# A change to a kernel

A Trainium2 kernel in raw Bass. Each change is traced through the code before it is run; then its result is given, and at the end why.

## The inputs

From the reference program:

~~~python
kernel_name = 'mk_seq_postln_d1_jaxref_r8_d5901f'
_drawn_inputs = setup_inputs
def setup_inputs(seed: int=0):
    np.random.seed(seed)
    _w = jnp.asarray
    def _L0_attn_setup():
        import jax, jax.numpy as jnp
        import numpy as np
        import math
        B, T, C = (2, 256, 256)
        NH, L = (16, 128)
        key = jax.random.key(seed)
        ks = jax.random.split(key, 7)
        s = 0.02
        return {'x': jax.random.normal(ks[0], (B, T, C), dtype=jnp.float32), 'W_lat': jax.random.normal(ks[1], (C, L), dtype=jnp.float32) * s, 'b_lat': jnp.zeros((L,), dtype=jnp.float32), 'W_d': jax.random.normal(ks[2], (C, NH * L), dtype=jnp.float32) * s, 'b_d': jnp.zeros((NH * L,), dtype=jnp.float32), 'W_proj': jax.random.normal(ks[3], (NH * L, C), dtype=jnp.float32) * s, 'b_proj': jnp.zeros((C,), dtype=jnp.float32)}
    _L0_attn_in = _L0_attn_setup()
    def _L0_ffn_setup():
        import jax, jax.numpy as jnp
        import numpy as np
        B, S, D, DFF = (4, 512, 256, 1024)
        CAPACITY_FACTOR = 0.5
        K = int(CAPACITY_FACTOR * S)
        key = jax.random.key(seed)
        ks = jax.random.split(key, 5)
        hidden_states = jax.random.normal(ks[0], (B, S, D), dtype=jnp.float32)
        router_weight = jax.random.normal(ks[1], (D,), dtype=jnp.float32) * 0.02
        router_bias = jnp.zeros((1,), dtype=jnp.float32)
        w1 = jax.random.normal(ks[2], (D, DFF), dtype=jnp.float32) * (1.0 / np.sqrt(D))
        b1 = jnp.zeros((DFF,), dtype=jnp.float32)
        w2 = jax.random.normal(ks[3], (DFF, D), dtype=jnp.float32) * (1.0 / np.sqrt(DFF))
        b2 = jnp.zeros((D,), dtype=jnp.float32)
        return {'hidden_states': hidden_states, 'router_weight': router_weight, 'router_bias': router_bias, 'w1': w1, 'b1': b1, 'w2': w2, 'b2': b2}
    _L0_ffn_in = _L0_ffn_setup()
    _d = {'L0_attn_x': _L0_attn_in['x'], 'L0_attn_W_lat': _L0_attn_in['W_lat'], 'L0_attn_b_lat': _L0_attn_in['b_lat'], 'L0_attn_W_d': _L0_attn_in['W_d'], 'L0_attn_b_d': _L0_attn_in['b_d'], 'L0_attn_W_proj': _L0_attn_in['W_proj'], 'L0_attn_b_proj': _L0_attn_in['b_proj'], 'L0_ffn_router_weight': _L0_ffn_in['router_weight'], 'L0_ffn_router_bias': _L0_ffn_in['router_bias'], 'L0_ffn_w1': _L0_ffn_in['w1'], 'L0_ffn_b1': _L0_ffn_in['b1'], 'L0_ffn_w2': _L0_ffn_in['w2'], 'L0_ffn_b2': _L0_ffn_in['b2']}
    _x0 = _d['L0_attn_x']
    _d['L0_attn_x'] = jax.random.normal(jax.random.fold_in(jax.random.key(seed), 1), (2, 512, 256), dtype=_x0.dtype)
    del _x0
    return _d
def setup_inputs(seed=0):
    import zlib
    import numpy as np
    out = dict(_drawn_inputs(seed))
    spreads = {'L0_attn_b_lat': (0.0, 0.1),
     'L0_attn_b_d': (0.0, 2.0),
     'L0_attn_b_proj': (0.0, 0.1),
     'L0_ffn_b1': (0.0, 0.596),
     'L0_ffn_b2': (0.0, 0.411)}
    factors = {'L0_attn_W_d': 6.639}
    for name, (base, spread) in spreads.items():
        noise = np.random.default_rng([zlib.crc32(name.encode()), seed]).standard_normal(out[name].shape)
        drawn = base * np.exp(spread * noise) if base else spread * noise
        out[name] = jnp.asarray(drawn.astype(out[name].dtype))
    for name, factor in factors.items():
        out[name] = (out[name] * factor).astype(out[name].dtype)
    return out
~~~

## The kernel

This version passes the check below. Parts that the changes do not touch are left out, as marked.

~~~python
import math
from contextlib import ExitStack
import concourse.bass as bass
from concourse import mybir
F32 = mybir.dt.float32
F32R = mybir.dt.float32r
BF16 = mybir.dt.bfloat16
ACT = mybir.ActivationFunctionType
ALU = mybir.AluOpType
P = 128
BATCH, SEQ, DIM = 2, 512, 256
HEADS, LAT = 16, 128
FFN = 1024
KEEP = SEQ // 2
TILES = SEQ // P
CH = DIM // P
FCH = FFN // P
RCH = KEEP // P
UNITS = BATCH * HEADS
SCALE = 1.0 / math.sqrt(LAT)
EPS = 1e-5
# ... lines 22 to 29 stand in the diff
        def sb(name, shape, dt=F32, stack=top):
            return stack.enter_context(nc.sbuf_tensor(name, shape, dt))
        def sem(name):
            return top.enter_context(nc.semaphore(name))
        x1 = sb("x1", [P, BATCH * TILES, DIM])
        W2_AT = CH * FFN
        WF_COLS = W2_AT + FCH * DIM
        wf_raw = sb("wf_raw", [P, WF_COLS])
        wf_hi, wf_lo = (sb(n, [P, WF_COLS], F32R) for n in ("wf_hi", "wf_lo"))
        still = sb("still", [P, SEQ], BF16)
        ident = sb("ident", [P, P])
        ones_bf = sb("ones_bf", [P, 1], BF16)
        mask_row = sb("mask_row", [P, SEQ])
        earlier = sb("earlier", [P, P], BF16)
        iota_row = sb("iota_row", [P, KEEP])
        iota_col = sb("iota_col", [P, RCH])
        B_LAT, B_ONE, BIASES = HEADS, HEADS + 1, HEADS + 1 + FCH
        bias_rows = sb("bias_rows", [BIASES, P])
        bias_cols = sb("bias_cols", [P, BIASES])
        bproj_all = sb("bproj_all", [P, DIM])
        b2_all = sb("b2_all", [P, DIM])
        rw_all = sb("rw_all", [P, DIM])
        rb_all = sb("rb_all", [P, 1])
        zero = sb("zero", [P, 512])
        minus_half = sb("minus_half", [P, TILES])
        negmax = sb("negmax", [P, 2, TILES])
        sums = sb("sums", [P, 2, TILES])
        rinv = sb("rinv", [P, 2, TILES])
# ... lines 58 to 65 left out
        score_row = sb("score_row", [P, SEQ])
        beats = sb("beats", [P, TILES, SEQ], BF16)
        ties = sb("ties", [P, TILES, P], BF16)
        rank_row = sb("rank_row", [P, SEQ])
# ... lines 70 to 77 left out
        selT = sb("selT", [P, BATCH, RCH, SEQ], F32R)
        bank = [top.enter_context(nc.psum_tensor(f"bank{i}", [P, 512], F32)) for i in range(6)]
        ps_s3, ps_s2, ps_s10, ps_t0, ps_t1, ps_y = bank
        ps_q = ps_s3
        ps_out = top.enter_context(nc.psum_tensor("ps_out", [P, TILES, DIM], F32))
        def sems(name):
            return [sem(f"{name}{b}") for b in range(BATCH)]
        x_in = [[sem(f"x_in{b}_{half}") for half in range(2)] for b in range(BATCH)]
# ... lines 86 to 103 left out
        scores_ready, negmax_done, exp_done, rinv_done = (
            sem(n) for n in ("scores_ready", "negmax_done", "exp_done", "rinv_done"))
        norm_act, norm_dve = sem("norm_act"), sem("norm_dve")
        pt_ready, pt_last_done, pt_hi_done, pt_lo_done = (
            sem(n) for n in ("pt_ready", "pt_last_done", "pt_hi_done", "pt_lo_done"))
        y_ready, y_hi_done, y_lo_done = sem("y_ready"), sem("y_hi_done"), sem("y_lo_done")
# ... lines 110 to 126 left out
        def wait(eng, s, value):
            if not isinstance(value, int) or value > 0:
                eng.wait_ge(s, value)
# ... lines 130 to 133 left out
        xT_hi = [sb(f"xT_hi{b}", [P, CH, SEQ], F32R, att) for b in range(BATCH)]
        xT_lo = [sb(f"xT_lo{b}", [P, CH, SEQ], F32R, att) for b in range(BATCH)]
        kT = [sb(f"kT{b}", [P, SEQ], F32, att) for b in range(BATCH)]
        kT_hi = [sb(f"kT_hi{b}", [P, SEQ], F32R, att) for b in range(BATCH)]
        kT_lo = [sb(f"kT_lo{b}", [P, SEQ], F32R, att) for b in range(BATCH)]
        k_hi = [sb(f"k_hi{b}", [P, TILES - 1, LAT], F32R, att) for b in range(BATCH)]
        k_lo = [sb(f"k_lo{b}", [P, TILES - 1, LAT], F32R, att) for b in range(BATCH)]
        k_last = [sb(f"k_last{b}", [P, LAT], F32, att) for b in range(BATCH)]
        wd_raw = [sb(f"wd_raw{s}", [P, CH, LAT], F32, att) for s in range(2)]
        wd_hi = [sb(f"wd_hi{s}", [P, CH, LAT], F32R, att) for s in range(2)]
        wd_lo = [sb(f"wd_lo{s}", [P, CH, LAT], F32R, att) for s in range(2)]
        wp_raw = [sb(f"wp_raw{s}", [P, DIM], F32, att) for s in range(2)]
        wp_hi = [sb(f"wp_hi{s}", [P, DIM], F32R, att) for s in range(2)]
        wp_lo = [sb(f"wp_lo{s}", [P, DIM], F32R, att) for s in range(2)]
        qT_first = [sb(f"qT_first{s}", [P, P], F32, att) for s in range(2)]
        qT_hi = [sb(f"qT_hi{s}", [P, SEQ], F32R, att) for s in range(2)]
        qT_lo = [sb(f"qT_lo{s}", [P, SEQ], F32R, att) for s in range(2)]
        yT_hi, yT_lo = sb("yT_hi", [P, SEQ], F32R, att), sb("yT_lo", [P, SEQ], F32R, att)
        probs = [sb(f"probs{s}", [P, P_COLS], F32, att) for s in range(2)]
        pT_last = sb("pT_last", [P, P], F32, att)
        pT_hi, pT_lo = sb("pT_hi", [P, PT_COLS], F32R, att), sb("pT_lo", [P, PT_COLS], F32R, att)
        att.close()
        xs_hi = sb("xs_hi", [P, BATCH, CH, KEEP], F32R)
        xs_lo = sb("xs_lo", [P, BATCH, CH, KEEP], F32R)
        hid = sb("hid", [P, FCH, KEEP])
        gelu_first = sb("gelu_first", [P, 1])
        hid_hi = sb("hid_hi", [P, BATCH, FCH, KEEP], F32R)
        hid_lo = sb("hid_lo", [P, BATCH, FCH, KEEP], F32R)
        net_hi = sb("net_hi", [P, BATCH, RCH, DIM], F32R)
        net_lo = sb("net_lo", [P, BATCH, RCH, DIM], F32R)
# ... lines 164 to 172 stand in the diff
            def live(self, k):
                return 0 <= self.fixed + k < UNITS
            def batch(self, k):
                return (self.fixed + k) // HEADS
            def place(self, k):
                return (self.fixed + k) % 2
            def use(self, k):
                return self.turn + (self.fixed + k) // 2
            def head(self, k):
                return self.p + (k - self.batch(k) * HEADS)
        LOOPS = [(3, 5)]
        LAST = UNITS + 2
        def periods(eng, body):
            p = -1
            for first, times in LOOPS + [(LAST, 0)]:
                for q in range(p, first):
                    body(Period(q, q, 0))
                if times:
                    with eng.Fori(0, times) as i:
                        for q in range(first, first + 2):
                            body(Period(i * 2 + q, q, i))
                p = first + 2 * times
        WAKING, AWAKE = 6, 3
        CONSTS = 6
        AT_OUT = HEADS + 1
        (AT_STATS, AT_VARIANCE, AT_APPLY, AT_SCORE, AT_TURN, AT_COMPARE, AT_COMPARE_2, AT_RANK,
         AT_SELECT, AT_SELECT_T) = range(AT_OUT + 1, AT_OUT + 11)
        WF_PERIODS = range(13, 29)
# ... lines 201 to 203 left out
        hidden_banks = [ps_s10, ps_s3, ps_s2, ps_y]
# ... lines 205 to 208 left out
        def scatter_bank(b, j):
            if b:
                return (ps_t0, ps_t1, ps_s2, ps_s3)[j][:, 0:DIM]
            return (ps_t0, ps_t1)[j // 2][:, (j % 2) * DIM:(j % 2 + 1) * DIM]
# ... lines 213 to 218 left out
        def _(sp):
            wd = W_d.rearrange("(c p) n -> p c n", p=P)
            def load_wd(unit, place, head):
                wait(sp, wd_split, unit - 1)
                sp.dma_start(wd_raw[place][:], wd[:, :, bass.ds(head * LAT, LAT)]).then_inc(wd_in[place], 16)
            def load_wp(unit, place, head):
                wait(sp, wp_split, unit - 1)
                sp.dma_start(wp_raw[place][:], W_proj[bass.ds(head * LAT, LAT), :]).then_inc(wp_in[place], 16)
# ... lines 227 to 239 left out
            for dst, src in ((bproj_all, b_proj), (b2_all, b2), (rw_all, router_w), (rb_all, router_b)):
                n = src.shape[0]
                sp.dma_start(dst[:], src.rearrange("(a n) -> a n", a=1).broadcast_to([P, n])).then_inc(rows_in, 16)
            def period(at):
                if at.live(3) and at.fixed >= -1:
                    load_wd(at.p + 3, at.place(3), at.head(3))
                if at.live(0) and at.fixed >= 1:
                    load_wp(at.p, at.place(0), at.head(0))
# ... lines 248 to 254 left out
            for b, j0, j1 in STORES:
                sp.wait_ge(ln_done[b], TILES + j1)
                sp.dma_start(out[b, j0 * P:j1 * P].rearrange("(j p) d -> p j d", p=P),
                             x1[:, b * TILES + j0:b * TILES + j1, :]).then_inc(stored[b], 16)
# ... lines 259 to 261 left out
        def _(pe):
            def product(dst, left, right, first=True, last=True, check=False):
                (lh, ll), (rh, rl) = left, right
                pe.matmul(dst, lh, rh, start=first, stop=False, skip_group_check=check)
                pe.matmul(dst, lh, rl, start=False, stop=False, skip_group_check=check)
                return pe.matmul(dst, ll, rh, start=False, stop=last, skip_group_check=check)
            def turn_x(b):
                for half in range(2):
                    pe.wait_ge(x_in[b][half], 16)
                    for c in range(CH):
                        dst = (ps_t0, ps_t1)[c]
                        if b and half == 0:
                            pe.wait_ge(x_split, c + 1)
                        for j in range(2 * half, 2 * half + 2):
                            last = pe.transpose(dst[:, j * P:(j + 1) * P],
                                                x_nat[:, b * TILES + j, c * P:(c + 1) * P], ident[:, :])
                        if half:
                            last.then_inc(x_turned, 1)
            def project_k(b):
# ... lines 281 to 284 left out
                for c in range(CH):
                    pe.wait_ge(x_split, CH * b + c + 1)
                    last = product(ps_kT, (wlat_hi[:, c, :], wlat_lo[:, c, :]),
                                   (xT_hi[b][:, c, :], xT_lo[b][:, c, :]), c == 0, c == CH - 1)
                last.then_inc(kT_ready, 1)
            def turn_k(b):
# ... lines 291 to 293 left out
                for j in range(TILES):
                    last = pe.transpose(ps_k[:, j * P:(j + 1) * P], kT[b][:, j * P:(j + 1) * P], ident[:, :])
                last.then_inc(k_turned, 1)
            def keep_awake(times):
                for _ in range(times):
# ... lines 299 to 304 left out
            pe.transpose(ps_s2[:, 0:BIASES], bias_rows[:, :], ident[0:BIASES, 0:BIASES]).then_inc(bias_turned, 1)
# ... lines 306 to 308 left out
            for c in range(CH):
                last = product(ps_q[:, :], (wd_hi[0][:, c, :], wd_lo[0][:, c, :]),
                               (xT_hi[0][:, c, :], xT_lo[0][:, c, :]), c == 0, c == CH - 1)
            last.then_inc(q_ready, 1)
            turn_x(1)
            turn_k(0)
            pe.wait_ge(bias_done, 1)
            def scores(at, js):
                p, b, s = at.p, at.batch(0), at.place(0)
                if at.fixed == b * HEADS:
                    pe.wait_ge(kT_split, b + 1)
                    pe.wait_ge(kT_done, b + 1)
                for j in js:
                    n = (j + 1) * P
                    dst = score_bank[j]
                    if j == 3:
                        wait(pe, q_lo_done, p + 1)
                    if j:
                        wait(pe, negmax_done, p * 4 - {3: 3, 2: 2, 1: 0}[j])
                    t = slice(j * P, (j + 1) * P)
                    if j:
                        last = product(dst, (qT_hi[s][:, t], qT_lo[s][:, t]), (kT_hi[b][:, 0:n], kT_lo[b][:, 0:n]))
                    else:
                        wait(pe, q_first_done, p + 1)
                        last = pe.matmul(dst, qT_first[s][:, :], kT[b][:, 0:P], start=True, stop=True)
                    if j != 1:
                        last.then_inc(scores_ready, 1)
            def turn(at, n):
                p, s = at.p, at.place(-1)
# ... lines 338 to 354 stand in the diff
                wait(pe, wd_split, at.p + 2)
                wait(pe, negmax_done, at.p * 4 + 1)
                for c in range(CH):
                    last = product(ps_q[:, :], (wd_hi[s][:, c, :], wd_lo[s][:, c, :]),
                                   (xT_hi[b][:, c, :], xT_lo[b][:, c, :]), c == 0, c == CH - 1)
                last.then_inc(q_ready, 1)
            def project(at):
                b, s = at.batch(-2), at.place(-2)
                head = at.fixed - 2 - b * HEADS
                wait(pe, wp_split, at.p - 1)
                wait(pe, y_lo_done, at.p - 1)
                if head == 0:
                    if b:
                        pe.wait_ge(out_taken, 2 * b)
                    else:
                        pe.wait_ge(k_split, BATCH)
                        pe.wait_ge(kT_done, BATCH)
                        pe.wait_ge(kT_split, BATCH)
                for j in range(TILES):
                    t = slice(j * P, (j + 1) * P)
                    last = product(ps_out[:, j, :], (yT_hi[:, t], yT_lo[:, t]), (wp_hi[s][:, :], wp_lo[s][:, :]),
                                   head == 0 and j % 2 == 0, head == HEADS - 1, True)
                    if j == 1 and at.fixed == LAST - 1:
                        last.then_inc(proj_half, 1)
                last.then_inc(proj_done, 1)
            def values(at):
                p, b = at.p, at.batch(-1)
                if at.fixed - 1 == b * HEADS:
# ... lines 383 to 396 stand in the diff
                    last = pe.transpose(dst[:, j * P:(j + 1) * P], score[:, b, j:j + 1].to_broadcast([P, P]), ident[:, :])
                last.then_inc(score_turned[b], 1)
            def rank_cols(b, dst):
                pe.wait_ge(compared[b], 3 * TILES - 1)
                for j in range(TILES):
                    for i in range(TILES):
                        pe.matmul(dst[:, j:j + 1], beats[:, i, j * P:(j + 1) * P], ones_bf[:, 0:1],
                                  start=(i == 0), stop=False)
                    last = pe.matmul(dst[:, j:j + 1], ties[:, j, :], ones_bf[:, 0:1], start=False, stop=True)
                last.then_inc(rank_ready[b], 1)
            def rank_rows(b, dst):
                pe.wait_ge(rank_done[b], 1)
                for j in range(TILES):
                    last = pe.transpose(dst[:, j * P:(j + 1) * P], rank[:, j:j + 1].to_broadcast([P, P]), ident[:, :])
                last.then_inc(rank_row_ready[b], 1)
            def gather(b, tiles=range(TILES)):
                pe.wait_ge(x1_split[b], 2)
                pe.wait_ge(negmax_done, 4 * UNITS)
                if b:
                    pe.wait_ge(xs_split[0], CH)
                    pe.wait_ge(gelu_done[0], FCH)
                for j in tiles:
                    pe.wait_ge(sel_done[b], j + 1)
                    for c in range(CH):
                        t, cs = b * TILES + j, slice(c * P, (c + 1) * P)
                        pe.matmul(chosen_bank(c), x1_hi[:, t, cs], sel[:, t, :], start=(j == 0), stop=False,
                                  skip_group_check=True)
                        last = pe.matmul(chosen_bank(c), x1_lo[:, t, cs], sel[:, t, :], start=False,
                                         stop=(j == TILES - 1), skip_group_check=True)
                        if j == TILES - 1:
                            last.then_inc(gathered[b], 1)
            def hidden(b, fs):
                for f in fs:
# ... lines 430 to 438 left out
                    for c in range(CH):
                        w = slice(c * FFN + f * P, c * FFN + (f + 1) * P)
                        last = product(hidden_bank(f), (wf_hi[:, w], wf_lo[:, w]),
                                       (xs_hi[:, b, c, :], xs_lo[:, b, c, :]), c == 0, c == CH - 1)
                    last.then_inc(hid_ready[b], 1)
            def start_net():
# ... lines 445 to 447 left out
                for r in range(RCH):
                    for part in (b2_hi, b2_lo):
                        pe.matmul(ps_out[:, 2 * r:2 * r + 2, :], ones_row[:, :],
                                  part[:, :].unsqueeze(1).broadcast_to([1, BATCH, DIM]), start=part is b2_hi,
                                  stop=False, skip_group_check=True)
            def net_out(b, r, fs=range(FCH)):
                for f in fs:
                    if r == 0:
                        pe.wait_ge(hid_split[b], f + 1)
                    w = slice(W2_AT + f * DIM, W2_AT + (f + 1) * DIM)
                    t = slice(r * P, (r + 1) * P)
                    last = product(net_bank(b, r), (hid_hi[:, b, f, t], hid_lo[:, b, f, t]),
                                   (wf_hi[:, w], wf_lo[:, w]), False, f == FCH - 1, True)
                    if f == FCH - 1:
                        last.then_inc(net_ready[b], 1)
            def scatter(b):
# ... lines 464 to 470 left out
                for q in range(RCH):
                    pe.wait_ge(net_split[b], q + 1)
                    for j in range(TILES):
                        one = selT[:, b, q, j * P:(j + 1) * P]
                        dst, first = scatter_bank(b, j), q == 0 and (b > 0 or j % 2 == 0)
                        pe.matmul(dst, one, net_hi[:, b, q, :], start=first, stop=False, skip_group_check=True)
                        last = pe.matmul(dst, one, net_lo[:, b, q, :], start=False, stop=(q == RCH - 1),
                                         skip_group_check=True)
                        if q == RCH - 1 and (b or j % 2):
                            last.then_inc(scattered[b], 1)
            def period(at):
                if at.live(0):
# ... lines 483 to 487 left out
                if at.live(-1):
                    turn(at, 0)
                    turn(at, 1)
                if at.live(0):
                    scores(at, (1, 0))
                if at.live(1) and at.fixed >= 0:
                    queries(at)
                if at.live(1):
                    if at.live(-1):
# ... lines 497 to 499 left out
                    if at.live(-2):
                        project(at)
                else:
# ... lines 503 to 506 left out
                    if at.live(-2):
                        project(at)
                    if at.live(-1):
                        turn(at, 2)
                if at.live(-1):
                    values(at)
                if at.fixed in (AT_TURN, AT_SELECT, AT_RANK):
                    pe.wait_ge(pt_lo_done, at.p * 3 - 1)
                if at.fixed == AT_TURN:
                    turn_scores(0, ps_t1)
                if at.fixed == AT_RANK:
                    rank_cols(0, ps_t1)
                if at.fixed == AT_SELECT:
                    rank_rows(0, ps_t1)
# ... lines 521 to 525 left out
            turn_scores(1, ps_t0)
# ... lines 527 to 529 left out
            rank_cols(1, ps_t0)
            rank_rows(1, ps_t1)
# ... lines 532 to 538 left out
        def _(act):
            def split_queries(k, place, head):
                wait(act, q_ready, k + 1)
                wait(act, scores_ready, k * 3 - 3)
                bias = bias_cols[:, bass.ds(head, 1)]
                act.activation(qT_first[place][:, :], ps_q[:, 0:P], ACT.Identity, bias=bias,
                               scale=1.0).then_inc(q_first_done, 1)
                act.activation(qT_hi[place][:, P:], ps_q[:, P:], ACT.Identity, bias=bias,
                               scale=1.0).then_inc(q_hi_done, 1)
            def x_high(b):
                for c in range(CH):
                    act.wait_ge(x_turned, CH * b + c + 1)
                    act.copy(xT_hi[b][:, c, :], (ps_t0, ps_t1)[c][:, :]).then_inc(x_hi_done, 1)
            def kT_high(b):
                act.wait_ge(*((kT_done, b + 1) if b else (kT_ready, 1)))
                act.activation(kT_hi[b][:, :], ps_kT, ACT.Identity, bias=bias_cols[:, B_LAT:B_LAT + 1],
                               scale=1.0).then_inc(kT_hi_done, 1)
            def k_high(b):
                act.wait_ge(k_turned, b + 1)
                act.copy(k_last[b][:, :], ps_k[:, SEQ - P:]).then_inc(k_last_done, 1)
                act.copy(k_hi[b][:, :, :], ps_k[:, 0:SEQ - P].rearrange("p (j l) -> p j l", l=LAT)).then_inc(k_hi_done, 1)
            x_high(0)
            act.wait_ge(bias_done, 1)
            kT_high(0)
            split_queries(0, 0, 0)
            x_high(1)
            k_high(0)
            def exps(at, js):
                s = at.place(0)
                for j in js:
                    wait(act, negmax_done, at.p * 4 + 4 - j)
                    act.activation(p_tile(s, j), p_tile(s, j), ACT.Exp, bias=negmax[:, s, j:j + 1],
# ... lines 571 to 579 stand in the diff
                    wait(act, y_ready, p - 1)
                    wait(act, proj_done, p - 2)
                    act.copy(yT_hi[:, :], ps_y[:, :]).then_inc(y_hi_done, 1)
                if at.fixed - 1 == AT_TURN:
                    row_of_scores(0, ps_t1)
                if at.fixed - 1 == AT_RANK:
                    col_of_ranks(0, ps_t1)
                if at.fixed - 1 == AT_SELECT:
                    row_of_ranks(0, ps_t1)
                if at.fixed == 1:
                    k_high(1)
                if at.live(-1):
                    wait(act, y_ready, p - 1)
                    turned(at, 0)
                    turned(at, 1)
                if at.fixed == UNITS:
                    act.wait_ge(consts, CONSTS)
                    act.activation(gelu_first[:, :], zero[:, 0:1], ACT.Gelu_apprx_tanh)
# ... lines 598 to 607 stand in the diff
                    act.mul(p_tile(at.place(0), 3), p_tile(at.place(0), 3),
                            rinv[:, at.place(0), 3:4]).then_inc(norm_act, 1)
                if at.fixed == 0:
                    kT_high(1)
                if at.fixed in (AT_COMPARE_2, AT_RANK):
                    x1_high(0, at.fixed - AT_COMPARE_2)
            def x1_high(b, half):
                t = slice(b * TILES + 2 * half, b * TILES + 2 * half + 2)
                act.wait_ge(ln_done[b], 2 * half + 2)
                act.copy(x1_hi[:, t, :], x1[:, t, :]).then_inc(x1_hi_done[b], 1)
            def row_of_scores(b, src):
                act.wait_ge(score_turned[b], 1)
                if b:
                    act.wait_ge(compared[0], 3 * TILES - 1)
                act.copy(score_row[:, :], src[:, :]).then_inc(score_row_done[b], 1)
                act.activation(half_tanh[:, b, :], score[:, b, :], ACT.Tanh, bias=0.0, scale=0.5).then_inc(tanh_done[b], 1)
            def row_of_ranks(b, src):
                act.wait_ge(rank_row_ready[b], 1)
                if b:
                    act.wait_ge(selT_done[0], RCH)
                act.copy(rank_row[:, :], src[:, :]).then_inc(rank_row_done[b], 1)
            def col_of_ranks(b, src):
                act.wait_ge(rank_ready[b], 1)
                if b:
                    act.wait_ge(sel_done[0], TILES)
                    act.wait_ge(rank_row_ready[0], 1)
                act.copy(rank[:, :], src[:, 0:TILES]).then_inc(rank_done[b], 1)
            def gelu(b, f):
# ... lines 636 to 640 left out
            def hidden_high(b, f):
                act.wait_ge(gelu_done[b], f + 1)
                act.copy(hid_hi[:, b, f, :], hid[:, f, :]).then_inc(hid_hi_done[b], 1)
# ... lines 644 to 651 left out
            def chosen(b):
                for c in range(CH):
                    act.wait_ge(gathered[b], c + 1)
                    act.copy(xs_hi[:, b, c, :], chosen_bank(c)).then_inc(xs_hi_done[b], 1)
            def net_high(b, r):
                act.wait_ge(net_ready[b], r + 1)
                act.copy(net_hi[:, b, r, :], net_bank(b, r)).then_inc(net_hi_done[b], 1)
            periods(act, period)
            hidden_layer(0)
            row_of_scores(1, ps_t0)
# ... lines 662 to 664 left out
            col_of_ranks(1, ps_t0)
            row_of_ranks(1, ps_t1)
# ... lines 667 to 676 left out
        def _(dve):
            def queries_low(k, place, head):
                wait(dve, q_hi_done, k + 1)
                dve.scalar_tensor_tensor(qT_lo[place][:, P:], ps_q[:, P:], bias_cols[:, bass.ds(head, 1)],
                                         qT_hi[place][:, P:].bitcast(F32), ALU.add, ALU.subtract).then_inc(q_lo_done, 1)
            dve.memset(still[:, :], 0.0).then_inc(still_filled, 1)
            def x_low(b, c):
                dve.wait_ge(x_hi_done, CH * b + c + 1)
                dve.tensor_tensor(xT_lo[b][:, c, :], (ps_t0, ps_t1)[c][:, :],
                                  xT_hi[b][:, c, :].bitcast(F32), ALU.subtract).then_inc(x_split, 1)
# ... lines 687 to 689 left out
                                  ALU.add).then_inc(kT_done, 1)
            def kT_low(b):
                dve.wait_ge(kT_hi_done, b + 1)
                dve.scalar_tensor_tensor(kT_lo[b][:, :], ps_kT, bias_cols[:, B_LAT:B_LAT + 1],
                                         kT_hi[b][:, :].bitcast(F32), ALU.add, ALU.subtract).then_inc(kT_split, 1)
            def k_low(b):
                dve.wait_ge(k_hi_done, b + 1)
                dve.tensor_tensor(k_lo[b][:, :, :], ps_k[:, 0:SEQ - P].rearrange("p (j l) -> p j l", l=LAT),
                                  k_hi[b][:, :, :].bitcast(F32), ALU.subtract).then_inc(k_split, 1)
            dve.wait_ge(wlat_in, 16)
            dve.tensor_copy(wlat_hi[:], wlat_raw[:]).then_inc(wlat_hi_done, 1)
            dve.wait_ge(wlat_hi_done, 1)
            dve.tensor_tensor(wlat_lo[:], wlat_raw[:], wlat_hi[:].bitcast(F32), ALU.subtract).then_inc(wlat_split, 1)
            for c in range(CH):
                x_low(0, c)
            dve.wait_ge(bias_turned, 1)
            dve.tensor_copy(bias_cols[:, :], ps_s2[:, 0:BIASES]).then_inc(bias_done, 1)
            dve.wait_ge(bias_done, 1)
            kT_low(0)
            kT_bias(0)
            queries_low(0, 0, 0)
            x_low(1, 0)
            dve.wait_ge(mask_done, 1)
            def maxima(at, js):
                s = at.place(0)
                for j in js:
                    dve.tensor_tensor_reduce(p_tile(s, j), score_bank[j], mask_row[:, (TILES - 1 - j) * P:],
                                             -SCALE, -MASKED, ALU.add, ALU.min,
# ... lines 718 to 725 stand in the diff
                    wait(dve, scores_ready, p * 3 + 1)
                if at.live(-2):
                    wait(dve, y_hi_done, p - 1)
                    dve.tensor_tensor(yT_lo[:, :], ps_y[:, :], yT_hi[:, :].bitcast(F32),
                                      ALU.subtract).then_inc(y_lo_done, 1)
                if at.live(0):
                    maxima(at, (3,))
                early_piece(at)
                if at.live(0):
                    wait(dve, scores_ready, p * 3 + 2)
                if at.live(-1):
                    turned(at, 0)
                if at.live(0):
                    maxima(at, (2,))
                    wait(dve, scores_ready, p * 3 + 3)
                if at.live(-1):
                    turned(at, 1)
                if at.fixed == UNITS:
                    chosen_low(0)
                if at.live(0):
                    maxima(at, (1, 0))
# ... lines 747 to 768 stand in the diff
                if at.fixed == AT_STATS:
                    take_out(0, 1)
                if at.fixed == AT_VARIANCE:
                    layernorm_stats(0, 0, 1)
                if at.fixed == AT_APPLY:
                    layernorm_apply(0, 0, 0)
                if at.fixed == AT_SCORE:
                    router_dots(0, 0)
                if at.fixed == AT_TURN:
                    router_scores(0)
                if at.fixed == AT_COMPARE:
                    compare(0, (0,))
                if at.fixed == AT_COMPARE_2:
                    compare(0, (2,))
                if at.fixed == AT_SELECT:
                    select(0, range(0, 2))
                if at.fixed == AT_SELECT_T:
                    select_turned(0, 0)
            def late_piece(at):
                if at.fixed == 1:
                    kT_low(1)
                if at.fixed == AT_OUT:
                    take_out(0, 0)
                if at.fixed == AT_STATS:
                    layernorm_stats(0, 0, 0)
                if at.fixed == AT_VARIANCE:
                    for half in range(2):
                        variance(0, 0, half)
# ... lines 797 to 809 left out
            def take_out(b, half):
                dve.wait_ge(*((proj_half, 1) if b and half == 0 else (proj_done, (b + 1) * HEADS)))
                dve.wait_ge(x1_started, b + 1)
                t = slice(b * TILES + 2 * half, b * TILES + 2 * half + 2)
                dve.tensor_tensor(x1[:, t, :], ps_out[:, 2 * half:2 * half + 2, :], x1[:, t, :],
                                  ALU.add).then_inc(out_taken, 1)
            def layernorm_stats(b, which, half):
                k = which * BATCH + b
                tiles = range(2 * half, 2 * half + 2)
                if which == 0:
                    dve.wait_ge(out_taken, 2 * b + half + 1)
                for j in tiles:
# ... lines 822 to 824 left out
            def variance(b, which, half):
# ... lines 826 to 830 left out
                t = slice(2 * half, 2 * half + 2)
                dve.tensor_scalar(ve[:, k, t], mv[:, k, t, 1], EPS, None, ALU.add).then_inc(var_done[b], 1)
            def layernorm_apply(b, which, half):
                k = which * BATCH + b
                dve.wait_ge(rstd_done[b], 2 * which + half + 1)
                for j in range(2 * half, 2 * half + 2):
                    r = x1[:, b * TILES + j, :]
                    dve.tensor_scalar(r, r, mv[:, k, j, 0:1], rstd[:, k, j:j + 1],
                                      ALU.subtract, ALU.mult).then_inc(ln_done[b], 1)
            def router_dots(b, half):
                if b == 0:
                    dve.wait_ge(consts, CONSTS)
                for j in range(2 * half, 2 * half + 2):
                    dve.wait_ge(ln_done[b], j + 1)
                    dve.scalar_tensor_tensor(sel[:, b * TILES + j, :], x1[:, b * TILES + j, :], 1.0,
                                             rw_all[:, :], ALU.mult, ALU.mult,
# ... lines 847 to 850 left out
            def compare(b, tiles):
# ... lines 852 to 854 left out
                for t in tiles:
# ... lines 856 to 858 left out
                    if own < SEQ:
                        dve.tensor_scalar(beats[:, t, own:], score_row[:, own:], mine, None,
                                          ALU.is_le).then_inc(compared[b], 1)
                    dve.scalar_tensor_tensor(ties[:, t, :], score_row[:, t * P:own], mine, earlier[:, :],
                                             ALU.is_equal, ALU.mult).then_inc(compared[b], 1)
            def select(b, tiles):
                dve.wait_ge(rank_done[b], 1)
                for j in tiles:
# ... lines 867 to 872 left out
            def weights(b):
                dve.wait_ge(tanh_done[b], 1)
                dve.tensor_scalar(weight[:, b, :], half_tanh[:, b, :], 0.5, 0.5, ALU.mult, ALU.add).then_inc(weight_done[b], 1)
            def chosen_low(b):
                for c in range(CH):
                    dve.wait_ge(xs_hi_done[b], c + 1)
                    dve.tensor_tensor(xs_lo[:, b, c, :], chosen_bank(c),
                                      xs_hi[:, b, c, :].bitcast(F32), ALU.subtract).then_inc(xs_split[b], 1)
            def net_low(b, r):
                dve.wait_ge(net_hi_done[b], r + 1)
                dve.tensor_tensor(net_lo[:, b, r, :], net_bank(b, r), net_hi[:, b, r, :].bitcast(F32),
                                  ALU.subtract).then_inc(net_split[b], 1)
            def add_up(b, j):
# ... lines 886 to 890 left out
                dve.scalar_tensor_tensor(r, scatter_bank(b, j),
                                         weight[:, b, j:j + 1], r, ALU.mult, ALU.add,
# ... lines 893 to 910 left out
            for f in range(FCH):
                dve.wait_ge(hid_hi_done[1], f + 1)
                dve.tensor_tensor(hid_lo[:, 1, f, :], hid[:, f, :], hid_hi[:, 1, f, :].bitcast(F32),
                                  ALU.subtract).then_inc(hid_split[1], 1)
# ... lines 915 to 923 left out
            for half in range(2):
                for j in range(2 * half, 2 * half + 2):
                    add_up(1, j)
                t = slice(2 * half, 2 * half + 2)
                dve.wait_ge(sum_done[1], 2 * half + 2)
                dve.tensor_scalar(minus_mean[:, t], z_sum[:, t], -1.0 / DIM, None,
                                  ALU.mult).then_inc(minus_mean_done, 1)
            for half in range(2):
                t = slice(2 * half, 2 * half + 2)
                dve.wait_ge(squares_done, 2 * half + 2)
                dve.tensor_scalar(ve[:, 2 * BATCH - 1, t], squares[:, t], 1.0 / DIM, EPS,
                                  ALU.mult, ALU.add).then_inc(var_done[1], 1)
            for half in range(2):
                dve.wait_ge(rstd_done[1], 2 + half + 1)
                for j in range(2 * half, 2 * half + 2):
                    z = x1[:, TILES + j, :]
                    dve.tensor_scalar(z, z, minus_mean[:, j:j + 1], rstd[:, 2 * BATCH - 1, j:j + 1],
                                      ALU.add, ALU.mult).then_inc(ln_done[1], 1)
        @block.gpsimd
        def _(pool):
            def split(hi, lo, src, hi_done, split_done, number):
                nothing = zero[0:src.shape[0], 0:src.free_size()]
                if len(src.shape) == 3:
                    nothing = nothing.rearrange("p (a c) -> p a c", a=src.shape[1])
                pool.tensor_tensor(hi, src, nothing, ALU.add).then_inc(hi_done, 1)
                wait(pool, hi_done, number + 1)
                pool.tensor_tensor(lo, src, hi.bitcast(F32), ALU.subtract).then_inc(split_done, 1)
            def split_wd(unit, place, use):
                wait(pool, wd_in[place], (use + 1) * 16)
                wait(pool, q_ready, unit - 1)
                split(wd_hi[place][:], wd_lo[place][:], wd_raw[place][:], wd_hi_done, wd_split, unit)
            pool.memset(ident[:, :], 0.0).then_inc(filled, 1)
            pool.memset(zero[:, :], 0.0).then_inc(filled, 1)
            pool.wait_ge(filled, 2)
            pool.affine_select(out=ident[:, :], in_=ident[:, :], compare_op=ALU.not_equal, fill=1.0, base=0,
# ... lines 959 to 963 left out
            last = mask_row[:, SEQ - P:]
            pool.affine_select(out=last, in_=last, compare_op=ALU.is_ge, fill=MASKED, base=0,
# ... lines 966 to 968 left out
            def period(at):
                if at.live(2):
                    split_wd(at.p + 2, at.place(2), at.use(2))
                if at.live(-1):
                    s = at.place(-1)
                    wait(pool, wp_in[s], (at.use(-1) + 1) * 16)
                    wait(pool, proj_done, at.p - 2)
# ... lines 976 to 988 left out
                if at.fixed in WF_PERIODS:
# ... lines 990 to 993 left out
                    part = slice(n * WF_PART, (n + 1) * WF_PART)
# ... lines 995 to 1009 left out
            def inverse_deviation(b, which, half):
                k = which * BATCH + b
                t = slice(2 * half, 2 * half + 2)
# ... lines 1013 to 1015 left out
            def x1_low(b, half):
                t = slice(b * TILES + 2 * half, b * TILES + 2 * half + 2)
                pool.wait_ge(x1_hi_done[b], half + 1)
                pool.tensor_tensor(x1_lo[:, t, :], x1[:, t, :], x1_hi[:, t, :].bitcast(F32),
                                   ALU.subtract).then_inc(x1_split[b], 1)
# ... lines 1021 to 1024 left out
            def hidden_low(f):
                pool.wait_ge(hid_hi_done[0], f + 1)
                pool.tensor_tensor(hid_lo[:, 0, f, :], hid[:, f, :], hid_hi[:, 0, f, :].bitcast(F32),
                                   ALU.subtract).then_inc(hid_split[0], 1)
# ... lines 1029 to 1043 left out
def kernel(**inputs):
# ... lines 1045 to 1053 left out
    out = nc.dram_tensor("out", (BATCH, SEQ, DIM), F32, kind="ExternalOutput").ap()
# ... lines 1055 to 1057 left out
~~~

## The check

Each version is built for the chip and then run in the instruction-level simulator with its race detector on. The run must end, and the outputs must be finite and agree with the reference within bounds. A version can fail by a data race, a semaphore race, a deadlock, NaN or inf, wrong values, a read of memory that it has not written, or a refusal by the build. The simulator fills memory that was never written with NaN and refuses most reads of bytes that still belong to an earlier tile. The race detector takes semaphore waits and drains, with what follows from them, as order. Queue order serves between TensorE's matmuls and transposes, except in the row-tile case below; on another engine it does not order a compute instruction's write after an earlier compute instruction's read, whatever the distance. It also counts as data races, when nothing orders them, two engines on one PSUM bank and 32-partition quadrant, reads included; two matmuls from different row tiles of one tiling mode into one bank and quadrant; and two Pool instructions in which different Q7 cores both read or both write the same 16 partitions, the cores being counted from each operand's start partition. A wait on an engine's compute instruction covers its earlier compute instructions. Most reads of SBUF or PSUM bytes last written under another tensor's name are refused, padding included.

## Change 1, to the kernel above

~~~diff
--- before.py
+++ after.py
@@ -22,8 +22,8 @@
 MASKED = -1.0e38
 P_OFF = [P * (j * (j + 1) // 2) for j in range(TILES)]
 P_COLS = P * TILES * (TILES + 1) // 2
-PT_OFF = {2: 0, 1: 2 * P, 0: 5 * P}
-PT_COLS = 9 * P
+PT_SLOT = {0: range(2, 10, 2), 1: range(0, 15, 5), 2: range(7, 11, 2)}
+PT_COLS = 11 * P
 def mk_layer_kernel(nc, x, W_lat, b_lat, W_d, b_d, W_proj, b_proj, router_w, router_b,
                     w1, b1, w2, b2, out):
     with ExitStack() as top:
@@ -164,9 +164,20 @@
         def p_tile(s, j):
             return probs[s][:, P_OFF[j]:P_OFF[j] + (j + 1) * P]
         score_bank = {3: ps_s3[:, :], 2: ps_s2[:, 0:3 * P], 1: ps_s10[:, 2 * P:4 * P], 0: ps_s10[:, 0:P]}
-        turns = [([0], ps_t0, ps_t0[:, :], slice(PT_OFF[0], PT_OFF[0] + 4 * P)),
-                 ([1], ps_t1, ps_t1[:, 0:3 * P], slice(PT_OFF[1], PT_OFF[1] + 3 * P)),
-                 ([3, 2], ps_t0, ps_t0[:, P:3 * P], slice(PT_OFF[2], PT_OFF[2] + 2 * P))]
+        turns = [([(3, 0), (3, 2), (3, 1), (3, 3)], ps_t0, 8, 1),
+                 ([(2, 1), (2, 0), (2, 2)], ps_t1, 5, 1),
+                 ([(1, 1), (0, 0), (1, 0)], ps_t0, 0, 2)]
+        for tiles, _, slot, step in turns:
+            for a, (j, i) in enumerate(tiles):
+                assert j == 3 and i == 3 or PT_SLOT[i][j - i] == slot + a * step
+        def turned_from(n):
+            return turns[n][1][:, 0:3 * P].rearrange("p (a c) -> p a c", c=P)
+        def turned_to(pT, n):
+            _, _, slot, step = turns[n]
+            return pT[:, :].rearrange("p (a c) -> p a c", c=P)[:, slot:slot + 2 * step + 1:step, :]
+        def values_of(pT, i, j0, j1):
+            slots = PT_SLOT[i][j0 - i:j1 - i]
+            return pT[:, :].rearrange("p (a c) -> p a c", c=P)[:, slots[0]:slots[-1] + 1:slots.step, :]
         class Period:
             def __init__(self, p, fixed, turn):
                 self.p, self.fixed, self.turn = p, fixed, turn
@@ -338,17 +349,19 @@
                 tiles, dst, _, _ = turns[n]
                 if n == 0:
                     wait(pe, norm_act, p)
+                    wait(pe, pt_last_done, p - 1)
+                elif n == 1:
+                    wait(pe, norm_dve, p * 3 - 2)
+                else:
                     wait(pe, norm_dve, p * 3)
+                    wait(pe, pt_last_done, p)
                 wait(pe, pt_lo_done, p * 3 - (3, 4, 2)[n])
                 if n == 1 and at.fixed - 1 in (AT_TURN, AT_SELECT, AT_RANK):
                     pe.wait_ge({AT_TURN: score_row_done, AT_SELECT: rank_row_done, AT_RANK: rank_done}[at.fixed - 1][0], 1)
                 if at.fixed == 1 and n < CH:
                     pe.wait_ge(x_split, CH + n + 1)
-                a = 0
-                for i in tiles:
-                    for j in range(i, TILES):
-                        last = pe.transpose(dst[:, a:a + P], p_tile(s, j)[:, i * P:(i + 1) * P], ident[:, :])
-                        a += P
+                for a, (j, i) in enumerate(tiles):
+                    last = pe.transpose(dst[:, a * P:(a + 1) * P], p_tile(s, j)[:, i * P:(i + 1) * P], ident[:, :])
                 last.then_inc(pt_ready, 1)
             def queries(at):
                 b, s = at.batch(1), at.place(1)
@@ -383,14 +396,18 @@
                     pe.wait_ge(k_split, b + 1)
                     pe.wait_ge(k_last_done, b + 1)
                 wait(pe, y_lo_done, p - 1)
-                for i in range(TILES - 1):
-                    wait(pe, pt_lo_done, p * 3 - 2 + i)
-                    n = (TILES - i) * P
-                    t = slice(PT_OFF[i], PT_OFF[i] + n)
-                    product(ps_y[:, SEQ - n:], (k_hi[b][:, i, :], k_lo[b][:, i, :]),
-                            (pT_hi[:, t], pT_lo[:, t]), i == 0, False)
+                def keys(i, j0, j1, first=False, last=False):
+                    return product(ps_y[:, j0 * P:j1 * P], (k_hi[b][:, i, :], k_lo[b][:, i, :]),
+                                   (values_of(pT_hi, i, j0, j1), values_of(pT_lo, i, j0, j1)), first, last, True)
+                wait(pe, pt_lo_done, p * 3 - 1)
+                keys(2, 2, 4, first=True)
                 wait(pe, pt_last_done, p)
-                pe.matmul(ps_y[:, SEQ - P:], k_last[b][:, :], pT_last[:, :], start=False, stop=True).then_inc(y_ready, 1)
+                pe.matmul(ps_y[:, SEQ - P:], k_last[b][:, :], pT_last[:, :], start=False, stop=False,
+                          skip_group_check=True)
+                keys(0, 2, 4)
+                wait(pe, pt_lo_done, p * 3)
+                keys(1, 1, 4)
+                keys(0, 0, 2, last=True).then_inc(y_ready, 1)
             def turn_scores(b, dst):
                 pe.wait_ge(score_done[b], 1)
                 for j in range(TILES):
@@ -571,9 +588,9 @@
                                    scale=-1.0, accum_out=sums[:, s, j:j + 1]).then_inc(exp_done, 1)
             def turned(at, n):
                 wait(act, pt_ready, at.p * 3 - 2 + n)
-                if n == 2:
-                    act.copy(pT_last[:, :], ps_t0[:, 0:P]).then_inc(pt_last_done, 1)
-                act.copy(pT_hi[:, turns[n][3]], turns[n][2]).then_inc(pt_hi_done, 1)
+                if n == 0:
+                    act.copy(pT_last[:, :], ps_t0[:, 3 * P:]).then_inc(pt_last_done, 1)
+                act.copy(turned_to(pT_hi, n), turned_from(n)).then_inc(pt_hi_done, 1)
             def period(at):
                 p = at.p
                 if at.live(-2):
@@ -598,10 +615,10 @@
                     chosen(0)
                 if at.live(0):
                     exps(at, (3, 2))
+                if at.live(-1):
+                    turned(at, 2)
                 if at.live(1) and at.fixed >= 0:
                     split_queries(p + 1, at.place(1), at.head(1))
-                if at.live(-1):
-                    turned(at, 2)
                 if at.live(0):
                     exps(at, (1, 0))
                     wait(act, rinv_done, p + 1)
@@ -718,8 +735,8 @@
                                              accum_out=negmax[:, s, j:j + 1]).then_inc(negmax_done, 1)
             def turned(at, n):
                 wait(dve, pt_hi_done, at.p * 3 - 2 + n)
-                _, _, src, dst = turns[n]
-                dve.tensor_tensor(pT_lo[:, dst], src, pT_hi[:, dst].bitcast(F32), ALU.subtract).then_inc(pt_lo_done, 1)
+                dve.tensor_tensor(turned_to(pT_lo, n), turned_from(n), turned_to(pT_hi, n).bitcast(F32),
+                                  ALU.subtract).then_inc(pt_lo_done, 1)
             def period(at):
                 p = at.p
                 if at.live(0):
@@ -747,22 +764,26 @@
                 if at.fixed == 0:
                     x_low(1, 1)
                     k_low(0)
+                if at.live(-1):
+                    turned(at, 2)
                 if at.live(1) and at.fixed >= 0:
                     queries_low(p + 1, at.place(1), at.head(1))
                 if at.fixed == 0:
                     kT_bias(1)
-                if at.live(-1):
-                    turned(at, 2)
                 s = at.place(0)
                 if at.live(0):
                     wait(dve, exp_done, p * 4 + 4)
                     dve.reciprocal(rinv[:, s, :], sums[:, s, :]).then_inc(rinv_done, 1)
+                    wait(dve, rinv_done, p + 1)
+                    normalise(at, (2,))
                 late_piece(at)
                 if at.live(0):
-                    wait(dve, rinv_done, p + 1)
-                    for j in (2, 1, 0):
-                        dve.tensor_scalar(p_tile(s, j), p_tile(s, j), rinv[:, s, j:j + 1], None,
-                                          ALU.mult).then_inc(norm_dve, 1)
+                    normalise(at, (1, 0))
+            def normalise(at, js):
+                s = at.place(0)
+                for j in js:
+                    dve.tensor_scalar(p_tile(s, j), p_tile(s, j), rinv[:, s, j:j + 1], None,
+                                      ALU.mult).then_inc(norm_dve, 1)
             def early_piece(at):
                 if at.fixed == 1:
                     k_low(1)
~~~

### Trace

1. Hunks in order.
- H1: `PT_OFF` becomes `PT_SLOT`; `pT_hi`, `pT_lo` grow from 9 to 11 blocks of 128 columns.
- H2: `turns` regrouped as (query tile j, key tile i) in `ps_t0`, `ps_t1`, `ps_t0`; new strided views.
- H3: PE `turn` waits on `norm_act`, `norm_dve`, `pt_last_done`; transposes follow the list.
- H4: PE `values` rewritten on `ps_y`.
- H5: ACT `pT_last` copy moves to n=0, source `ps_t0[:, 3P:]`.
- H6: ACT `turned(at, 2)` moves before `split_queries`.
- H7: DVE `turned` uses the views.
- H8: DVE `turned(at, 2)` moves before `queries_low`; `normalise` is split around `late_piece`.

2. Slots. `PT_SLOT[0]` = 2,4,6,8; `[1]` = 0,5,10; `[2]` = 7,9.
- Turn 0: (3,0)→8, (3,2)→9, (3,1)→10, equal to 8+a.
- Turn 1: (2,1)→5, (2,0)→6, (2,2)→7, equal to 5+a.
- Turn 2: (1,1)→0, (0,0)→2, (1,0)→4, equal to 2a.

The assert holds. `turned_to` gives 8:11:1, 5:8:1, 0:5:2, three blocks each, matching `turned_from`. Slots 1 and 3 are never written. The growth is 1 KiB per tensor; the total cannot be formed, since sizes are left out.

3. Reads in `values`.
- `keys(2,2,4)` reads slots 7,9 into columns 256:512.
- `keys(0,2,4)` reads 6,8 into 256:512.
- `keys(1,1,4)` reads 0,5,10 into 128:512.
- `keys(0,0,2)` reads 2,4 into 0:256.

Slots 1 and 3 are not read. With `pT_last` all ten causal blocks appear once, each in the columns of its j. The steps are at most 640 elements and the highest slot, 10, ends at element 1408 of the 1408-element row, so every block stays in its partition.

4. Written-bits of `ps_y`. The Trainium skill, "PSUM — Partial Sum Buffer", states that a first matmul clears the bits of the whole bank on the quadrants written, and that later matmuls overwrite where the bit is clear. `first=True` writes 256:512 and clears 0:256. `keys(1,1,4)` overwrites 128:256 and adds on 256:512. `keys(0,0,2)` overwrites 0:128 and adds on 128:256. The sums come out right; the mixed case is element by element, and `skip_group_check` is `True` on all.

5. Transposes against normalisation. In period p, `turn` handles unit p−1.
- n=0 reads tile 3 only: `norm_act >= p`.
- n=1 reads tile 2 only: it is the first `norm_dve` increment of period p−1, number 3(p−1)+1 = 3p−2.
- n=2 reads tiles 1, 0: number 3p.

At p=1 the values are 1, 1, 3; at p=32 they are 32, 94, 96. All match.

6. Reuse of `ps_t0`, `ps_t1`. After period p, `pt_lo_done` is 3p. Turn 0 waits 3p−3, DVE's turn-2 read of the previous period. Turn 1 waits 3p−4, the previous `ps_t1` read. Turn 2 waits 3p−2 and `pt_last_done >= p`, both reads of turn 0. DVE's read waits `pt_hi_done` 3p−2, from the ACT copy issued after the `pT_last` copy, so the two engines are apart on the bank.

7. Overwrite of `pT_hi`, `pT_lo`, `pT_last`. Does `values(p−1)` finish first? ACT has `wait(act, y_ready, p - 1)` before `turned(at, 0)`, and `y_ready` sits on the last matmul of `values`. DVE follows through `pt_hi_done`. The reads wait `pt_lo_done` 3p−1 (slots 5–10), `pt_last_done` p, then 3p (slots 0,2,4). Closed.

8. Next write of `probs[s]`. `maxima` in period p+1 writes what `turn(p, 2)` read. DVE ran `turned(at, 2)` in period p behind `pt_hi_done` 3p, which follows `pt_ready` 3p. Ordered.

9. `rinv`, `sums`, in-place `normalise`. `wait(dve, rinv_done, p + 1)` now precedes `normalise(at, (2,))` and therefore `(1, 0)`. `exp_done >= 4p+4` precedes the reciprocal. ACT's `exps` overwrite `sums[:, s]` at p+2 behind `negmax_done`, a later DVE instruction. No gap.

10. Moved `turned(at, 2)` and cycles. PE order in a period from turn 0 to `values`: turn 0, turn 1, `scores(at, (1, 0))`, `queries`, then lines 497–499, `project`, `values`. Lines 497–499 are left out; the printed else branch holds `turn(at, 2)` after `project`.
- ACT turn 2 needs `pt_ready` 3p. PE turn 2 needs `norm_dve` 3p (previous period), `pt_last_done` p and `pt_lo_done` 3p−2, all earlier on ACT and DVE.
- `queries` needs `negmax_done` 4p+1 (`maxima (3,)`, early) and `wd_split`.
- `project` needs `y_lo_done` p−1, early.
- `scores` j=0 needs `q_first_done` p+1, from period p−1.

None needs `split_queries(p+1)`. Turn 1 needs `norm_dve` 3p−2, given in p−1. No cycle.

11. Does the swap remove an order? `split_queries` keeps its waits `q_ready` k+1 and `scores_ready` 3k−3. `queries_low` keeps `q_hi_done`. `scores(p+1)` j=3 waits `q_lo_done` p+2 before rewriting `ps_s3`. ACT reads `ps_q` while DVE may read `ps_t0`: different banks.

12. The removed `norm_dve >= 3p` at turn 0. It made turns 0 and 1 follow all DVE work of period p−1, `late_piece` included. What does `late_piece` touch? Printed: `kT_low(1)` at period 1, reading `ps_kT`, then `take_out` and stats on `ps_out` and `x1`. Turns 0 and 1 of period 2 write `ps_t0` and `ps_t1`; turn 0 now waits only `pt_lo_done` 3, issued before `late_piece(1)`, and turn 1 waits `norm_dve` 4, also before it. If `ps_kT` were either bank this would race. The definition of `ps_kT` is left out. The printed lines constrain it: `kT_high(1)` (ACT, end of period 0) and `kT_low(1)` (late in period 1) both read it, while turns of period 1 write both `ps_t0` and `ps_t1` in between. It cannot be either bank in the passing code. `project` at head 0 waits `kT_split >= BATCH` before writing `ps_out`, which points there, and that wait stays.

13. Router uses of `ps_t1`. `turn_scores`, `rank_cols`, `rank_rows` wait `pt_lo_done` 3p−1, still the `ps_t1` read. Turn 1 of the next period waits on ACT's copy semaphore. At period 1, `x_split >= CH+n+1` still guards turns 0 and 1. The rest of `late_piece` (797–809) is left out; the printed compare and select helpers read SBUF copies.

14. Scores of period p. `scores` j=1 waits `negmax_done` 4p, j=0 follows it on TensorE in `ps_s10`; that bank's readers are `maxima (1, 0)` of p−1, number 4p. Independent of the removed wait.

15. Last periods. At p=32 the else branch runs `project`, `turn(at, 2)` with `pt_last_done` 32, `norm_dve` 96; `values` waits `pt_lo_done` 95, 96. ACT gives `pt_last_done` 32 before `chosen(0)`. The order of `chosen` relative to turn 2 is unchanged. Each semaphore has one incrementing engine, with the same totals.

16. Weighing. No printed line yields a fault. The riskiest new accesses are turn 0 running ahead of `late_piece`, closed by `pt_lo_done >= 3p−3` for `ps_t0` and by step 12, and the overwrite in `keys(1, 1, 4)`, closed by `first=True` on the bank. Residual risks are the build's treatment of 3-D strided float32r moving operands and the space. The forecast is a pass.

Verdict before the run: it passes the check (chance of passing: 80 in 100).

### Result

The version passed the check. It also gave the right result on a Trainium2 chip.

## Why change 1 passed

A near version failed with a data race:

~~~text
PsumBankConflict: PSUM bank conflict (core 0): DVE READ(bank3) and the earlier Activation READ(bank3) both use PSUM bank 3, partitions 0-31, and nothing orders them: the earlier instruction is Activation instruction #21 and engine DVE is only synchronized with Activation instructions through #20.
Prior Instruction I-2500 : ACT TensorCopy out=[dt.float32@pT_last_set:[[128, 128], [1, 128]]] in=[dt.float32@bank3_set+384:[[512, 128], [1, 128]]]  update:S[pt_last_done]++1
[cut]
~~~

From that version to this one:

~~~diff
--- before.py
+++ after.py
@@ -589,7 +589,7 @@
             def turned(at, n):
                 wait(act, pt_ready, at.p * 3 - 2 + n)
-                act.copy(turned_to(pT_hi, n), turned_from(n)).then_inc(pt_hi_done, 1)
                 if n == 0:
                     act.copy(pT_last[:, :], ps_t0[:, 3 * P:]).then_inc(pt_last_done, 1)
+                act.copy(turned_to(pT_hi, n), turned_from(n)).then_inc(pt_hi_done, 1)
             def period(at):
                 p = at.p
~~~

The tightest place is PSUM bank 3, `ps_t0`, after turn 0. It now has three readers: two ScalarE copies and VectorE's `turned`, which waits only on `wait(dve, pt_hi_done, at.p * 3 - 2 + n)`. The `pT_last` copy reads columns 384 to 511 and VectorE reads columns 0 to 383, yet the Trainium skill, "PSUM — Partial Sum Buffer", states that two engines on one bank and quadrant collide even when both read and their columns are disjoint.

The order inside ScalarE's `turned` keeps them apart. `act.copy(pT_last[:, :], ps_t0[:, 3 * P:])` is issued before the copy that increments `pt_hi_done`, and by the check's rule a wait on an engine's compute instruction covers its earlier compute instructions.

The near version issues the `pT_last` copy second. Its message names that copy: I-2500, reading `bank3_set+384`, Activation instruction #21, with DVE synchronized only through #20, likely the `pT_hi` copy. The DVE instruction is cut from the message; it is likely the `pT_lo` subtraction for n = 0. `wait(pe, pt_last_done, p)` holds back TensorE only. The near version on a chip: not run. The same skill page reports a collision error and wrong read data for that pair when the accesses overlap.

Before the change the same order, under `if n == 2`, gave this protection.

The trace in hindsight. The forecast was right. Step 6 decided it: VectorE's read waits on `pt_hi_done`, "from the ACT copy issued after the `pT_last` copy", which is the order the near version reverses. One clause of step 12 is too narrow: turn 0 of period 2 waits not only on `pt_lo_done` 3 but also on `norm_act` 2 and `pt_last_done` 1. `norm_act` 2 follows `rinv_done` 2, which VectorE also gives before `late_piece`, so the step's conclusion stands.

Step 10 rested on the left-out lines that likely hold `turn(at, 2)`. Step 12 inferred the bank of `ps_kT` without its definition, and step 13 leaned on the unprinted rest of `late_piece`. The pass shows no deadlock or detected race at those places. It also settles the two doubts of step 16: the build accepted the strided float32r moving operands and the larger `pT_hi` and `pT_lo`, and the chip run gave the right result.

To carry over. When a PSUM read is moved or added on one engine while another engine reads the same bank and quadrant behind a single semaphore, check that the compute instruction carrying that increment is, or follows, the last of the first engine's accesses to the bank that nothing else orders against that read; disjoint columns do not separate them.
